# A change to a kernel

A Trainium2 kernel in raw Bass. Each change is traced through the code before it is run; then its result is given, and at the end why.

## The inputs

The reference program's inputs, by name, type and shape:

~~~text
L0_attn_x: float32 [8, 512, 128]
L0_attn_Wq: float32 [128, 128]
L0_attn_bq: float32 [128]
L0_attn_Wk: float32 [128, 128]
L0_attn_bk: float32 [128]
L0_attn_Wv: float32 [128, 128]
L0_attn_bv: float32 [128]
L0_attn_Wo: float32 [128, 128]
L0_attn_bo: float32 [128]
L0_ffn_W1: float32 [8, 128, 512]
L0_ffn_b1: float32 [8, 512]
L0_ffn_W2: float32 [8, 512, 128]
L0_ffn_b2: float32 [8, 128]
L0_ffn_Wr: float32 [128, 8]
L0_ffn_br: float32 [8]
L1_attn_Wq: float32 [128, 128]
L1_attn_Wk: float32 [128, 128]
L1_attn_Wv: float32 [128, 128]
L1_attn_Wo: float32 [128, 128]
L1_ffn_router_w: float32 [16, 128]
L1_ffn_router_b: float32 [16]
L1_ffn_w1: float32 [16, 128, 512]
L1_ffn_b1: float32 [16, 512]
L1_ffn_w2: float32 [16, 512, 128]
L1_ffn_b2: float32 [16, 128]
~~~

## The kernel

This version passes the check below. Parts that the changes do not touch are left out, as marked.

~~~python
from contextlib import ExitStack
import concourse.bass as bass
import numpy as np
from concourse import mybir
ALU = mybir.AluOpType
ACT = mybir.ActivationFunctionType
F32 = mybir.dt.float32
BF16 = mybir.dt.bfloat16
I32 = mybir.dt.int32
U32 = mybir.dt.uint32
AX_X = mybir.AxisListType.X
P = 128
D = 128
BATCHES, SEQ = 8, 512
TOKENS = BATCHES * SEQ
NT = TOKENS // P
GT = SEQ // P
NG = NT // GT
HEADS = 16
HD = D // HEADS
DFF = 512
FC = DFF // P
LN_EPS = 1e-5
CAPACITY = -(-5 * TOKENS * 2 // (4 * 16))
E0, S0 = 8, 2
E1, S1 = 16, CAPACITY // P
MOE = [dict(E=E0, S=S0, tiles=TOKENS * 2 // (S0 * P) + E0 - 1), dict(E=E1, S=S1, tiles=E1)]
assert CAPACITY == S1 * P
SLOTS = max(m["tiles"] * m["S"] * P for m in MOE)
PAIRS = 2 * TOKENS
REGION = TOKENS + S0 * P
SPARE = MOE[0]["tiles"] * S0 * P - PAIRS
ROW = D + 1
TAG = 65536.0
NEG = -3.0e38
WROW = FC * P + FC * D + FC + D
# ... lines 37 to 44 left out
GROUPS = NG * 4
# ... lines 46 to 48 left out
V_RING = 3
EARLY = 8
LATE = 16
XCHUNKS = 4
RING = 4
PAIR = 2
# ... lines 55 to 100 left out
def build(nc, x_in, cst_in, w_in, ex0_in, ex1_in, out):
# ... lines 102 to 105 left out
    with ctx:
        def sb(name, shape, dt=F32):
            return ctx.enter_context(nc.sbuf_tensor(name, shape, dt))
        def sem(name):
            return ctx.enter_context(nc.semaphore(name))
        X = sb("X", [P, NT, D])
        CST = sb("CST", [P, CN])
        WT = sb("WT", [P, WN])
        BST = sb("BST", [P, NT, 6])
        LN = sb("LN", [P, 12, NT])
        MEAN, RSTD = LN[:, 0, :], LN[:, 1, :]
        YC = sb("YC", [P, 2, 2, GT, D])
        GATE = sb("GATE", [P, 2, NT])
        XS = sb("XS", [P, 2, GT, D])
        XT = sb("XT", [P, 2, SEQ])
        PS = ctx.enter_context(nc.psum_tensor("PS", [P, 8 * 512], F32))
        def bank(n, a=0, b=512):
            return PS[:, 512 * n + a:512 * n + b]
        def cst(name):
            a, n = CL[name]
            return CST[:, a:a + n]
        def wt(name):
            a, n = WL[name]
            return WT[:, a:a + n]
        ident = cst("ident")
# ... lines 131 to 150 left out
        LG = cv([GT, E1])
        RT = [cv([GT, E1]) for _ in range(3)]
        OH = cv([2, GT, E1])
        PL = cv([2, GT, E1])
        MB = cv([2, GT, E1], BF16)
# ... lines 156 to 161 left out
        ET = cv([MOE[0]["tiles"]], I32)
# ... lines 163 to 165 left out
        TS = cv([MOE[0]["tiles"]], I32)
        CNT = cv([E0], I32)
        JT = cv([E0, 16])
        XRB = cv([2, 2, GT, ROW])
        RKB = cv([2, GT * E0])
        shared = cv.at
        XR = cv([2, NT, ROW])
        WE = cv([RING, WROW])
        XP = cv([RING, S1, ROW])
        XPT = cv([PAIR, S1 * P])
        HT = cv([PAIR, FC, S1 * P])
# ... lines 177 to 186 left out
        VA = cv([V_RING * GT, HEADS, HD + 1])
# ... lines 188 to 191 left out
        OT = cv([SEQ])
        RD = cv([GT, 4])
        AO = cv([GT, D])
        AT = cv([SEQ])
# ... lines 196 to 205 left out
        LKF = cv([2, GT, D])
        LV = cv([2, GT, D + 1])
# ... lines 208 to 210 left out
        LAO = cv([2, GT, D])
        LAT = cv([2, SEQ])
        ZERO = sb("ZERO", [P, S0, ROW])
        ones_bf = sb("ones_bf", [P, P], BF16)
        before_bf = sb("before_bf", [P, P], BF16)
        BUFS = [nc.dram_tensor("dispatched0", (E0 * REGION + SPARE, ROW), F32).ap(),
                nc.dram_tensor("dispatched1", (E1 * REGION, ROW), F32).ap()]
# ... lines 218 to 221 left out
        s_zero, s_cleared = sem("zeros_made"), sem("scratch_cleared")
        s_dve, s_pool_chain = sem("dve_step"), sem("pool_step")
        s_var, s_sd = sem("variance_ready"), sem("deviation_ready")
        s_xs, s_tr, s_xt = sem("xs_ready"), sem("xs_transposed"), sem("xt_ready")
        s_row = sem("rows_copied")
        s_batch = [sem(f"batch_dispatched{u}") for u in range(2)]
        s_stats, s_rk = sem("batch_stats_ready"), sem("ranks_copied")
# ... lines 229 to 232 left out
        s_counts, s_tiles, s_tails = sem("counts_done"), sem("tiles_ready"), sem("tails_cleared")
        s_slot, s_disp = sem("slots_ready"), sem("rows_dispatched")
        s_xp = [sem(f"tile_rows_in{r}") for r in range(RING)]
        s_we = [sem(f"expert_in{r}") for r in range(RING)]
        s_xpt, s_xpc = sem("tile_transposed"), sem("tile_copied")
        s_h, s_g = sem("hidden_done"), sem("gelu_done")
        s_y, s_yc = sem("y_done"), sem("y_copied")
# ... lines 240 to 244 left out
        s_hi, s_r1, s_mid, s_lo = sem("hi_part"), sem("rest1"), sem("mid_part"), sem("lo_part")
        s_qd = sem("qk_parts_stored")
# ... lines 247 to 252 stand in the diff
        s_va, s_fill = sem("v_copied"), sem("stack_filled")
        s_st = [sem(f"stack_in{r}") for r in range(QK_RING)]
# ... lines 255 to 257 left out
        s_m, s_mr = sem("max_scores_done"), sem("max_done")
# ... lines 259 to 268 left out
        def ffn_of(L):
            return sum(k in (FFN0, FFN1) for k in SUBLAYERS[:L])
# ... lines 271 to 273 left out
        def first_kind(f):
            return sum(k == FFN0 for k in FFNS[:f])
# ... lines 276 to 296 left out
        def batch(n):
            return 0 <= n < NG
        class Chain:
# ... lines 300 to 305 left out
            def many(self, *all_ins):
                for ins in all_ins:
                    ins.then_inc(self.s, 1)
                self.n += len(all_ins)
                self.eng.wait_ge(self.s, self.n)
        @block.sync
        def _(sp):
            xs, n = x_in.rearrange("(t p) d -> p t d", p=P), NT // XCHUNKS
            for c in range(XCHUNKS):
# ... lines 315 to 317 left out
                sp.dma_start(X[:, n * c:n * c + n, :], xs[:, n * c:n * c + n, :]).then_inc(s_x[c], 16)
            sp.wait_ge(s_zero, 1)
            for e in range(E1):
                sp.dma_start(BUFS[1][e * REGION:e * REGION + CAPACITY, :].rearrange("(p r) c -> p r c", p=P),
                             ZERO[:, 0:1, :].to_broadcast((P, S1, ROW))).then_inc(s_cleared, 16)
            for a in range(E0 * REGION, E0 * REGION + SPARE, S0 * P):
                sp.dma_start(BUFS[0][a:a + S0 * P, :].rearrange("(p r) c -> p r c", p=P),
                             ZERO[:, :, :]).then_inc(s_cleared, 16)
            def fetch(L, i, u):
                f = ffn_of(L)
                src = YK[0:PAIRS, :].rearrange("(k t p) c -> p k t c", k=2, p=P)
                if not (isinstance(i, int) and i == 0):
                    sp.wait_ge(s_comb, i * 2 + (f * NG + u - 1))
                for k in range(2):
                    sp.dma_start(YC[:, u, k], src[:, k, bass.ds(i * (2 * GT) + u * GT, GT), :])\
# ... lines 333 to 337 left out
            def moe(L):
                if L and fused(L):
                    fetches(L - 1)
                f = ffn_of(L)
# ... lines 342 to 353 stand in the diff
                        sp.wait_ge(s_batch[u], 16 * 2 * GT * (NG // 2))
                else:
                    sp.wait_ge(s_disp, 16 * 2 * NT * sum(k in (FFN0, FFN1) and not hidden_route(j)
                                                         for j, k in enumerate(SUBLAYERS[:L + 1])))
                if f == 0:
# ... lines 359 to 377 stand in the diff
                        load(i, RING + c)
                for c in range(RING * (whole + 1), tiles):
                    load(0, c)
                for r in range(RING):
                    sp.wait_ge(s_yo[r], scattered0(f + 1, r))
# ... lines 383 to 386 left out
            def attention(L):
                def store_queries(b, n):
                    sp.dma_start(QKD[b, 0, PARTS * n:PARTS * n + PARTS].rearrange("a r t -> r a t"),
# ... lines 390 to 393 left out
                def store(b):
                    sp.wait_ge(s_lo, b)
# ... lines 396 to 398 left out
                def store_first():
                    sp.wait_ge(s_lo0, 1)
# ... lines 401 to 405 left out
                def load(G):
                    b, g, r, z = G // 4, G % 4, G % QK_RING, G % HI_RING
                    q, k = [QKD[b, w].rearrange("a (d h) t -> (a d) (h t)", h=HEADS) for w in range(2)]
                    own = slice(4 * g * SEQ, 4 * (g + 1) * SEQ)
                    upper = slice((4 * g + 2) * SEQ, 4 * (g + 1) * SEQ)
                    if G >= HI_RING:
                        sp.wait_ge(s_m, 8 * (G - HI_RING) + 8)
                    if G >= QK_RING:
                        sp.wait_ge(s_e, 16 * (G - QK_RING) + 16)
                    sp.dma_start(QS[0:QK_ROWS, r].rearrange("r h t -> r (h t)"), q[:, own]).then_inc(s_st[r], 16)
                    sp.dma_start(KS[0:QK_ROWS, r].rearrange("r h t -> r (h t)"), k[:, own]).then_inc(s_st[r], 16)
                    sp.dma_start(QH[HALF:P, z].rearrange("r h t -> r (h t)"), q[0:HALF, upper]).then_inc(s_hi_in[z], 16)
                    sp.dma_start(KH[HALF:P, z].rearrange("r h t -> r (h t)"), k[0:HALF, upper]).then_inc(s_hi_in[z], 16)
# ... lines 419 to 458 left out
        def _(pool):
            nc.gpsimd.memset(ZERO[:, :, :], 0.0).then_inc(s_zero, 1)
            chain = Chain(pool, s_pool_chain)
            def moe(L):
                f = ffn_of(L)
                m, T0 = moe_of(f), TILES0[ffn_of(L)]
                S, tiles = m["S"], m["tiles"]
                buf = BUFS[0 if S == S0 else 1]
# ... lines 467 to 480 left out
                def scatter(i, c):
                    tau, r = i * RING + c, c % RING
                    pool.wait_ge(s_yc, T0 + tau + 1)
# ... lines 484 to 493 left out
            def attention(L):
                def deviations(b):
                    cols = slice(b * GT, b * GT + GT)
                    pool.wait_ge(s_st1, b + 1)
                    deviation(cols).then_inc(s_rs1, 1)
                def rotate(b):
# ... lines 500 to 502 left out
                    pool.tensor_tensor(QR[:, :, :], QF[:, :, :], QP[:, 0], ALU.subtract).then_inc(s_r1, 1)
                    pool.wait_ge(s_mid, b)
                    pool.tensor_tensor(QP[:, 2], QR[:, :, :], QP[:, 1], ALU.subtract).then_inc(s_lo, 1)
                pool.wait_ge(s_fill, 2)
# ... lines 507 to 513 stand in the diff
                        route_rows(L + 1, b - 2)
                    if batch(b + 1) and b + 1 > 0:
# ... lines 516 to 521 stand in the diff
                chain.many(pool.tensor_tensor(a[2], me, mo, ALU.add),
                           pool.tensor_tensor(a[3], me, mo, ALU.subtract),
                           pool.tensor_tensor(a[4], m2e, m2o, ALU.add))
                chain.many(pool.tensor_scalar(a[0], a[2], 0.5, None, ALU.mult),
# ... lines 526 to 528 left out
                chain(pool.tensor_scalar(a[6], a[10], 1.0 / D, LN_EPS, ALU.mult, ALU.add))
                chain(pool.tensor_tensor(a[9], a[6], a[7], ALU.pow))
                chain(pool.tensor_tensor(a[10], a[9], a[9], ALU.mult))
# ... lines 532 to 549 stand in the diff
                ins.then_inc(s_xs2, 1)
                pool.wait_ge(s_xs2, r + 1)
                pool.tensor_copy(rows[:, 1, :, 0:D], rows[:, 0, :, 0:D]).then_inc(s_row, 1)
            def route_send(L, r):
                f, u, t0, E = ffn_of(L), r % 2, r * GT, E0
                cols = slice(t0, t0 + GT)
                rows = XRB[:, u]
                w = RKB[:, u, :].rearrange("p (a b) -> p a b", a=GT)
                half = PL[:, 0, :, 0:E]
                n = NG * f + r + 1
                m_ = MB[:, u].rearrange("p a b -> p (a b)")[:, 0:GT * E].rearrange("p (a b) -> p a b", a=GT)
                pool.wait_ge(s_mask, n)
                chain(pool.tensor_tensor(half[:, 0:2], m_[:, 0:2], m_[:, 2:4], ALU.add))
                chain(pool.tensor_tensor(SUMF[:, 0:E], half[:, 0], half[:, 1], ALU.add))
                more = pool.tensor_tensor(SUM[:, 1 - u, 0:E], SUM[:, u, 0:E], SUMF[:, 0:E], ALU.add)
                if r == NG - 1:
                    more.then_inc(s_sum, 1)
                else:
                    chain(more)
                pool.wait_ge(s_rk, r + 1)
                chain(pool.tensor_tensor(w, w, cst("region")[:, 0:E].unsqueeze(1).to_broadcast((P, GT, E)), ALU.add))
                chain(pool.tensor_tensor(PL[:, :, :, 0:E], OH[:, :, :, 0:E],
                                         w.unsqueeze(1).to_broadcast((P, 2, GT, E)), ALU.mult))
                chain(pool.tensor_tensor(PL[:, :, :, 8:12], PL[:, :, :, 0:4], PL[:, :, :, 4:8], ALU.add))
                chain(pool.tensor_tensor(PL[:, :, :, 12:14], PL[:, :, :, 8:10], PL[:, :, :, 10:12], ALU.add))
                chain(pool.tensor_tensor(R1[:, 9:11, cols].unsqueeze(3), PL[:, :, :, 12:13], PL[:, :, :, 13:14],
                                         ALU.add))
                pool.tensor_copy(SLOT[:, :, cols], R1[:, 9:11, cols]).then_inc(s_slot, 1)
                pool.wait_ge(s_slot, n)
                pool.wait_ge(s_row, n)
                for j in range(GT):
                    for k in range(2):
                        pool.indirect_dma_start(BUFS[0], bass.IndirectOffsetOnAxis(ap=SLOT[:, k, t0 + j:t0 + j + 1], axis=0),
                                                rows[:, k, j, :], None).then_inc(s_batch[u], 16)
# ... lines 584 to 589 left out
        def _(act):
            def deviation(L, i=None, u=0):
# ... lines 592 to 594 left out
                elif i is not None and fused(L):
                    act.wait_ge(s_var, i * 2 + (dev0(L) + u + 1))
                    cols = bass.ds(i * (2 * GT) + u * GT, GT)
                    act.activation(LN[:, 7, cols], LN[:, 6, cols], ACT.Sqrt).then_inc(s_sd, 1)
            def transposed_group(L, i, u):
                act.wait_ge(s_tr, i * 2 + (rows0(L) + u + 1))
                act.activation(XT[:, u, :], bank(u), ACT.Copy).then_inc(s_xt, 1)
            def moe(L):
                f = ffn_of(L)
                m, T0 = moe_of(f), TILES0[ffn_of(L)]
                S, tiles = m["S"], m["tiles"]
# ... lines 606 to 609 left out
                def rows(i, u, more=True):
                    transposed_group(L, i, u)
                    act.activation(XR[:, :, bass.ds(i * 2 * GT + u * GT, GT), 0:D],
                                   XS[:, u].unsqueeze(1).to_broadcast((P, 2, GT, D)), ACT.Copy)\
                       .then_inc(s_row, 1)
                    if more:
                        deviation(L, i + 1, u)
                if not hidden_route(L):
                    for i in range(0, NG // 2 - 1):
                        rows(i, 0)
# ... lines 620 to 625 stand in the diff
                    tau, r = i * RING + c, c % RING
                    for q in range(FC):
                        act.wait_ge(s_h, tau * FC + (T0 * FC + q + 1))
                        if q == 0 and not (isinstance(i, int) and i == 0 and c < PAIR):
                            act.wait_ge(s_y, T0 + tau - (PAIR - 1))
                        act.activation(HT[:, c % PAIR, q, 0:S * P], hidden_chunk(S, q),
                                       func, bias=WE[:, r, 2 * DFF + q:2 * DFF + q + 1]).then_inc(s_g, 1)
# ... lines 633 to 640 left out
            def attention(L):
                def front_rows(b):
                    act.wait_ge(s_tr, rows0(L) + b + 1)
                    act.activation(XT[:, 0, :], bank(7), ACT.Copy).then_inc(s_xt, 1)
                def first_parts():
                    act.wait_ge(s_v0, 1)
                    act.activation(LN[:, 8, 0:GT], LN[:, 6, 0:GT], ACT.Sqrt).then_inc(s_d0, 1)
                    front_rows(0)
                    for w in range(2):
                        act.wait_ge(s_rot0, w + 1)
                        act.activation(QP[:, 0, w, :], QF[:, w, :], ACT.Copy).then_inc(s_hi0, 1)
                        act.wait_ge(s_r10, w + 1)
                        act.activation(QP[:, 1, w, :], QR[:, w, :], ACT.Copy).then_inc(s_mid0, 1)
                def high_part(b):
                    act.wait_ge(s_rot, b)
                    act.wait_ge(s_qd, STORES * b)
                    act.activation(QP[:, 0], QF[:, :, :], ACT.Copy).then_inc(s_hi, 1)
# ... lines 658 to 669 stand in the diff
                        act.wait_ge(s_av, G - 1)
                    act.activation(PT[:, G % 2, j, k, :], bank(4 + k % 2),
                                   ACT.Exp, scale=float(1.0 / np.sqrt(HD))).then_inc(s_exp, 1)
                def values(G):
# ... lines 674 to 676 left out
                    act.activation(OT[:, :], bank(6), ACT.Copy).then_inc(s_ot, 1)
                def negmax(G):
# ... lines 679 to 681 left out
                    act.activation(NMT[0:32, :], bank(7, 0, P)[0:32, :], ACT.Copy).then_inc(s_nmt, 1)
                def out_rows(b):
                    act.wait_ge(s_ap, b + 1)
                    act.activation(AT[:, :], bank(7), ACT.Copy).then_inc(s_at, 1)
                def step(G, j):
                    b, g = G // 4, G % 4
                    has_e = 0 <= G < GROUPS
                    if has_e:
                        exp(G, j, 0)
                    if j == 0 and g == 2 and batch(b - 1):
                        out_rows(b - 1)
                    if j == 1 and 0 <= G + 1 < GROUPS:
# ... lines 694 to 701 stand in the diff
                        exp(G, j, 2)
# ... lines 703 to 710 stand in the diff
                        middle_part(b + 1)
                first_parts()
                for G in range(4 - EARLY, GROUPS + LATE):
                    for j in range(4):
                        step(G, j)
            def linear(L):
                deviation(L)
                def front(i, u):
# ... lines 719 to 722 left out
                    if not (isinstance(i, int) and i == 0):
                        act.wait_ge(s_kv, n - 2)
                    act.activation(LV[:, u, :, 0:D],
                                   PS[:, 1024:2048].rearrange("p (a b) -> p a b", a=GT)[:, :, D:2 * D],
                                   ACT.Copy).then_inc(s_lv, 1)
# ... lines 728 to 758 left out
        def _(pe):
            pe.wait_ge(s_cst, 16)
            pe.wait_ge(s_wt, 16)
            def transpose_group(L, i, u):
                pe.wait_ge(s_xs, i * 2 + (rows0(L) + u + 1))
                for j in range(GT):
                    mm = pe.transpose(bank(u, P * j, P * j + P), XS[:, u, j, :], ident)
                mm.then_inc(s_tr, 1)
            def moe(L):
                f = ffn_of(L)
                m, T0 = moe_of(f), TILES0[ffn_of(L)]
                E, S, tiles = m["E"], m["S"], m["tiles"]
                wr = wt("r0" if SUBLAYERS[L] == FFN0 else "r1")
                N = S * P
                def logits(i, u):
# ... lines 774 to 776 left out
                    for j in range(GT):
                        mm = pe.matmul(bank(2 + u, E * j, E * j + E), XT[:, u, P * j:P * j + P], wr,
                                       start=True, stop=True)
                    mm.then_inc(s_lg, 1)
                def ranks(i, u):
                    pe.wait_ge(s_mask, i * 2 + (NG * f + u + 1))
                    m_ = MB[:, u].rearrange("p a b -> p (a b)")[:, 0:GT * E]
                    pe.matmul(bank(4 + u, 0, GT * E), before_bf[:, :], m_, start=True, stop=False)
                    for j in range(GT - 1):
                        pe.matmul(bank(4 + u, E * (j + 1), E * GT).rearrange("p (a b) -> p a b", b=E), ones_bf[:, :],
                                  m_[:, E * j:E * j + E].unsqueeze(1).to_broadcast((P, GT - 1 - j, E)),
                                  start=False, stop=False)
                    pe.matmul(bank(4 + u, 0, GT * E).rearrange("p (a b) -> p a b", b=E), ones_bf[:, :],
                              SUM[:, u, 0:E].unsqueeze(1).to_broadcast((P, GT, E)), start=False, stop=True)\
                      .then_inc(s_rank, 1)
# ... lines 792 to 861 left out
            def attention(L):
                def turn_front(b):
                    pe.wait_ge(s_xs, rows0(L) + b + 1)
                    for a in range(GT):
                        mm = pe.transpose(bank(7, P * a, P * a + P), XS[:, b % 2, a, :], ident)
# ... lines 867 to 872 left out
                def values_front(b):
                    for a in range(GT):
                        mm = pe.matmul(bank(7, P * a, P * a + P), XT[:, 0, P * a:P * a + P], wt("wv"),
# ... lines 876 to 893 left out
                def weigh(G, k):
# ... lines 895 to 902 left out
                    for j in range(4):
                        mm = pe.matmul(bank(6)[32 * j:32 * j + HD + 1, :], VA[:, G // 4 % V_RING * GT + k, G % 4 * 4 + j, :],
                                       PT[:, G % 2, j, k, :], start=(k == 0), stop=(k == GT - 1))
                    if k == GT - 1:
                        mm.then_inc(s_av, 1)
# ... lines 908 to 911 left out
                def turn_values(G):
                    pe.wait_ge(s_ot, G + 1)
                    for a in range(GT):
                        mm = pe.transpose(bank(7, P * a, P * a + P), OT[:, P * a:P * a + P], ident)
                    mm.then_inc(s_tp, 1)
                def turn_out(b):
                    pe.wait_ge(s_td, 4 * b + 4)
                    for a in range(GT):
                        mm = pe.transpose(bank(7, P * a, P * a + P), AO[:, a, :], ident)
                    mm.then_inc(s_ap, 1)
                def project(b):
                    pe.wait_ge(s_at, b + 1)
                    for a in range(GT):
                        mm = pe.matmul(bank(7, P * a, P * a + P), AT[:, P * a:P * a + P], wt("wo"),
# ... lines 926 to 951 stand in the diff
                    b, g = G // 4, G % 4
                    has_e, has_m, has_w = 0 <= G < GROUPS, 0 <= G + AHEAD < GROUPS, 0 <= G - 1 < GROUPS
                    if has_e:
                        if j == 0:
# ... lines 956 to 974 stand in the diff
                    if j == 1 and g == 2 and batch(b - 1):
                        pe.wait_ge(*read)
                        project(b - 1)
                        read = (s_od, b)
                    if j == 2 and g == 2 and batch(b + 2):
# ... lines 980 to 982 left out
                    if j > 0 and g == 3 and batch(b + 2):
# ... lines 984 to 995 left out
                    if j == 0 and 0 <= G + 1 < GROUPS:
# ... lines 997 to 999 left out
                    if j == 1 and 0 <= G - 2 < GROUPS:
# ... lines 1001 to 1003 left out
                    if j == 3 and g == 1 and batch(b - 1):
                        pe.wait_ge(*read)
                        turn_out(b - 1)
                        read = (s_at, b)
# ... lines 1008 to 1014 stand in the diff
                    return read
                turn_front(0)
                pe.wait_ge(s_xt, rows0(L) + 1)
                for n in range(4):
                    pe.matmul(bank(n), wt(("wq", "wqr", "wk", "wkr")[n]), XT[:, 0, :], start=True, stop=True)\
                      .then_inc(s_proj, 1)
                read = (s_xt, rows0(L) + 1)
                for G in range(4 - EARLY, GROUPS + LATE):
                    for j in range(4):
                        read = step(G, j, read)
            def linear(L):
# ... lines 1026 to 1028 left out
                def f2(i, u):
                    n = i * 2 + (u + 1)
                    pe.wait_ge(s_xt, n + rows0(L))
                    pe.matmul(bank(4), wt("lq"), XT[:, u, :], start=True, stop=True).then_inc(s_lq, 1)
                def f3(i, u):
# ... lines 1034 to 1037 left out
                    for j in range(GT):
                        mm = pe.matmul(KVb[:, j, :], XT[:, u, P * j:P * j + P], wt("lkv"), start=True, stop=True)
                    mm.then_inc(s_lk, 1)
                def b1(i, u):
# ... lines 1042 to 1045 left out
                    for j in range(GT):
                        mm = pe.matmul(bank(4, 0, D + 1), LKF[:, u, j, :], LV[:, u, j, :],
                                       start=(j == 0), stop=(j == GT - 1))
                    mm.then_inc(s_kv, 1)
                def b2(i, u):
                    n = i * 2 + (u + 1)
                    pe.wait_ge(s_bd, n)
                    for j in range(GT):
                        mm = pe.matmul(PS[:, 2560 + 256 * j:2560 + 256 * j + D + HEADS],
                                       LQF[:, u, P * j:P * j + P], BD[:, u, :], start=True, stop=True)
                    mm.then_inc(s_ln, 1)
                def b3(i, u):
                    n = i * 2 + (u + 1)
                    pe.wait_ge(s_lao, n)
                    for j in range(GT):
                        mm = pe.transpose(bank(7, P * j, P * j + P), LAO[:, u, j, :], ident)
                    mm.then_inc(s_la, 1)
                def b4(i, u):
                    n = i * 2 + (u + 1)
                    pe.wait_ge(s_lat, n)
                    for j in range(GT):
                        mm = pe.matmul(bank(7, P * j, P * j + P), LAT[:, u, P * j:P * j + P], wt("lo"),
# ... lines 1068 to 1105 left out
        def _(dve):
# ... lines 1107 to 1174 left out
                E, S, tiles = m["E"], m["S"], m["tiles"]
# ... lines 1176 to 1179 left out
                        dve.tensor_scalar(XR[:, k, :, D], cst("tokid"), tag + k * TOKENS, None, ALU.add)\
# ... lines 1181 to 1194 left out
                def choose(i, u, steps):
                    t0 = i * (2 * GT) + GT * u
                    def best(k, scores):
                        m_, i_ = r[k][:, bass.ds(t0, GT)], r[2 + k][:, bass.ds(t0, GT)]
                        steps(dve.tensor_reduce(m_, scores, AX_X, ALU.max))
                        steps(dve.tensor_tensor(w[0], scores, m_.unsqueeze(2).to_broadcast((P, GT, E)), ALU.is_equal))
                        steps(dve.tensor_tensor(w[1], w[0], every("eoff"), ALU.mult))
                        steps(dve.tensor_reduce(i_, w[1], AX_X, ALU.min))
                        steps(dve.tensor_tensor(oh[k], every("eoff"), i_.unsqueeze(2).to_broadcast((P, GT, E)),
                                                ALU.is_equal))
                    n = i * 2 + (NG * f + u + 1)
                    dve.wait_ge(s_lg, n)
                    dve.tensor_tensor(lg, bank(2 + u, 0, GT * E).rearrange("p (a b) -> p a b", a=GT), rb, ALU.add)\
                       .then_inc(s_lgc, 1)
                    dve.wait_ge(s_lgc, n)
                    best(0, lg)
                    steps(dve.scalar_tensor_tensor(out=w[2], in0=oh[0], scalar=NEG, in1=lg,
                                                   op0=ALU.mult, op1=ALU.add))
                    best(1, w[2])
                    m_ = MB[:, u].rearrange("p a b -> p (a b)")[:, 0:GT * E].rearrange("p (a b) -> p a b", a=GT)
                    dve.tensor_tensor(m_, oh[0], oh[1], ALU.add).then_inc(s_mask, 1)
                    dve.wait_ge(s_mask, n)
                    steps(dve.tensor_reduce(SUMF[:, 0:E], m_.rearrange("p a b -> p b a"), AX_X, ALU.add))
                    steps(dve.tensor_tensor(SUM[:, 1 - u, 0:E], SUM[:, u, 0:E], SUMF[:, 0:E], ALU.add))
# ... lines 1219 to 1338 left out
            def attention(L):
# ... lines 1340 to 1403 left out
                def negmax(G):
                    mx = MX[:, G % 2].rearrange("p a b -> p (a b)")
                    dve.wait_ge(s_mr, 8 * G + 8)
# ... lines 1407 to 1410 left out
                    dve.scalar_tensor_tensor(out=NMF[:, 1, :], in0=mx, scalar=-1.0, in1=NMB[:, :],
                                             op0=ALU.mult, op1=ALU.subtract).then_inc(s_nmf, 1)
                def normalised(G):
# ... lines 1414 to 1416 left out
                    chain(dve.reciprocal(RD[:, :, :], sums[:, :, :, HD]))
# ... lines 1418 to 1423 left out
                def residual(b):
                    dve.wait_ge(s_op, b + 1)
                    xb = X[:, b * GT:b * GT + GT, :]
                    dve.tensor_tensor(xb, bank(7).rearrange("p (a b) -> p a b", a=GT), xb, ALU.add)\
                       .then_inc(s_od, 1)
# ... lines 1429 to 1435 stand in the diff
                    w = [RT[k][:, :, 0:E] for k in range(3)]
                    oh = [OH[:, k, :, 0:E] for k in range(2)]
                    R = [R1[:, k, cols] for k in range(4)]
                    eoff = cst("eoff")[:, 0:E].unsqueeze(1).to_broadcast((P, GT, E))
                    def largest(k, scores):
                        chain(dve.tensor_reduce(R[k], scores, AX_X, ALU.max))
                        chain(dve.tensor_tensor(w[0], scores, R[k].unsqueeze(2).to_broadcast((P, GT, E)), ALU.is_equal))
                    def first(k):
                        chain(dve.tensor_tensor(w[1], w[0], eoff, ALU.mult))
                        chain(dve.tensor_reduce(R[2 + k], w[1], AX_X, ALU.min))
                        chain(dve.tensor_tensor(oh[k], eoff, R[2 + k].unsqueeze(2).to_broadcast((P, GT, E)),
# ... lines 1447 to 1453 stand in the diff
                    if part == 1:
                        if r > 0:
                            dve.wait_ge(s_slot, n - 1)
                        first(0)
                    if part == 2:
                        chain(dve.scalar_tensor_tensor(out=w[2], in0=oh[0], scalar=NEG, in1=lg,
                                                       op0=ALU.mult, op1=ALU.add))
                        largest(1, w[2])
                    if part == 3:
                        first(1)
                        m_ = MB[:, u].rearrange("p a b -> p (a b)")[:, 0:GT * E].rearrange("p (a b) -> p a b", a=GT)
                        dve.tensor_tensor(m_, oh[0], oh[1], ALU.add).then_inc(s_mask, 1)
                def step(G, j):
                    b, g = G // 4, G % 4
                    has_m = 0 <= G + AHEAD < GROUPS
                    if j == 1 and g == 0 and batch(b + 1):
                        values_front(b + 1)
                    if j == 1 and g == 1 and batch(b + 2):
                        combine_front(b + 2, 1)
                    if j == 3 and g == 1 and batch(b + 2):
# ... lines 1474 to 1480 stand in the diff
                    if has_m:
                        maxima(G + AHEAD, j, 0)
                    if j == 1 and 0 <= G - 2 < GROUPS:
                        normalised(G - 2)
                    if has_m:
                        maxima(G + AHEAD, j, 1)
                    if j == 3 and has_m:
# ... lines 1488 to 1498 stand in the diff
                chain(dve.memset(VA[:, :, :, HD:HD + 1], 1.0))
                combine_front(0, 0)
# ... lines 1501 to 1510 left out
                for G in range(4 - EARLY, GROUPS + LATE):
# ... lines 1512 to 1586 left out
            dve.tensor_copy(before_bf[:, :], cst("before"))
# ... lines 1588 to 1645 left out
~~~

## The check

Each version is built for the chip and then run in the instruction-level simulator with its race detector on. The run must end, and the outputs must be finite and agree with the reference within bounds. A version can fail by a data race, a semaphore race, a deadlock, NaN or inf, wrong values, a read of memory that it has not written, or a refusal by the build. The simulator fills memory that was never written with NaN and refuses most reads of bytes that still belong to an earlier tile.

## Change 1, to the kernel above

~~~diff
--- before.py
+++ after.py
@@ -247,6 +247,7 @@
         s_st1, s_rs1 = sem("front_stats_ready"), sem("front_rstd_ready")
         s_xs2, s_tr2, s_xt2 = sem("batch_rows_ready"), sem("batch_rows_transposed"), sem("batch_rows_copied")
         s_av0 = sem("av_bank_cleared")
+        s_v7, s_d7 = sem("last_variance_ready"), sem("last_deviation_ready")
         s_v0, s_d0 = sem("first_variance_ready"), sem("first_deviation_ready")
         s_rot0, s_hi0, s_r10 = sem("first_half_roped"), sem("first_hi_half"), sem("first_rest1_half")
         s_mid0, s_lo0 = sem("first_mid_half"), sem("first_lo_half")
@@ -342,12 +343,28 @@
                 m, T0 = moe_of(f), TILES0[ffn_of(L)]
                 S, tiles, ex = m["S"], m["tiles"], ex_in[SUBLAYERS[L] == FFN1]
                 buf = BUFS[0 if S == S0 else 1]
+                def where(tau):
+                    if S == S0:
+                        row = sp.value_load(TS[0:1, bass.ds(tau, 1)], min_val=0, max_val=E0 * REGION + SPARE - S0 * P)
+                        e = sp.value_load(ET[0:1, bass.ds(tau, 1)], min_val=0, max_val=E0 - 1)
+                        return row, e
+                    return tau * REGION, tau
+                def rows_in(r, row):
+                    sp.dma_start(XP[:, r, 0:S, :], buf[bass.ds(row, S * P), :]
+                                 .rearrange("(j p) c -> p j c", p=P)).then_inc(s_xp[r], 16)
+                def expert_in(r, e):
+                    sp.dma_start(WE[:, r, :], ex[bass.ds(e, 1)].rearrange("o p n -> p (o n)"))\
+                      .then_inc(s_we[r], 16)
                 if S == S0:
                     sp.wait_ge(s_tiles, first_kind(f) + 1)
-                    for e in range(E0):
+                    for e in range(E0 // 2):
                         end = sp.value_load(CNT[0:1, e:e + 1], min_val=e * REGION, max_val=e * REGION + TOKENS)
                         sp.dma_start(buf[bass.ds(end, S0 * P), :].rearrange("(p r) c -> p r c", p=P),
                                      ZERO[:, :, :]).then_inc(s_tails, 16)
+                first = [where(r) for r in range(RING)]
+                for r in range(RING):
+                    expert_in(r, first[r][1])
+                if S == S0:
                     sp.wait_ge(s_tails, 16 * E0 * (first_kind(f) + 1))
                 if hidden_route(L):
                     for u in range(2):
@@ -359,19 +376,12 @@
                     sp.wait_ge(s_cleared, CLEARED)
                 def load(i, c):
                     tau, r = i * RING + c, c % RING
-                    if S == S0:
-                        row = sp.value_load(TS[0:1, bass.ds(tau, 1)], min_val=0, max_val=E0 * REGION + SPARE - S0 * P)
-                        e = sp.value_load(ET[0:1, bass.ds(tau, 1)], min_val=0, max_val=E0 - 1)
-                    else:
-                        row, e = tau * REGION, tau
-                    if not (isinstance(i, int) and i == 0 and c < RING):
-                        sp.wait_ge(s_yc, T0 + tau - (RING - 1))
-                    sp.dma_start(XP[:, r, 0:S, :], buf[bass.ds(row, S * P), :]
-                                 .rearrange("(j p) c -> p j c", p=P)).then_inc(s_xp[r], 16)
-                    sp.dma_start(WE[:, r, :], ex[bass.ds(e, 1)].rearrange("o p n -> p (o n)"))\
-                      .then_inc(s_we[r], 16)
-                for c in range(RING):
-                    load(0, c)
+                    row, e = where(tau)
+                    sp.wait_ge(s_yc, T0 + tau - (RING - 1))
+                    rows_in(r, row)
+                    expert_in(r, e)
+                for r in range(RING):
+                    rows_in(r, first[r][0])
                 whole = tiles // RING - 1
                 for i in range(0, whole):
                     for c in range(RING):
@@ -507,7 +517,7 @@
                 pool.wait_ge(s_st1, 1)
                 chain(pool.memset(LN[:, 7, :], -0.5))
                 chain(pool.memset(SUM[:, 0], 0.0))
-                for b in range(-EARLY // 4, NG + 4):
+                for b in range(-EARLY // 4, NG + 1):
                     if batch(b - 4):
                         route_send(L + 1, b - 4)
                     if batch(b - 2):
@@ -516,6 +526,10 @@
                         rotate(b + 1)
                     if batch(b + 2) and b + 2 > 0:
                         deviations(b + 2)
+                route_send(L + 1, NG - 3)
+                route_send(L + 1, NG - 2)
+                route_tags(L + 1, NG - 1)
+                route_send(L + 1, NG - 1)
             def deviation(cols):
                 me, m2e, mo, m2o = [BST[:, cols, k] for k in (1, 2, 4, 5)]
                 a = [LN[:, k, cols] for k in range(12)]
@@ -532,18 +546,20 @@
                 chain(pool.tensor_tensor(a[11], a[10], a[6], ALU.mult))
                 chain(pool.tensor_scalar(a[10], a[11], -0.5, 1.5, ALU.mult, ALU.add))
                 return pool.tensor_tensor(a[1], a[9], a[10], ALU.mult)
+            def route_tags(L, r):
+                f, u, cols = ffn_of(L), r % 2, slice(r * GT, r * GT + GT)
+                if r >= 2:
+                    pool.wait_ge(s_batch[u], 16 * 2 * GT * (r // 2))
+                for k in range(2):
+                    chain(pool.tensor_scalar(XRB[:, u, k, :, D], cst("tokid")[:, cols],
+                                             TAG * (f + 1) + k * TOKENS, None, ALU.add))
             def route_rows(L, r):
                 f, u, t0 = ffn_of(L), r % 2, r * GT
                 cols = slice(t0, t0 + GT)
                 rows = XRB[:, u]
                 pool.wait_ge(s_stats, r + 1)
                 chain(deviation(cols))
-                if r >= 2:
-                    pool.wait_ge(s_batch[u], 16 * 2 * GT * (r // 2))
-                for k in range(2):
-                    pool.tensor_scalar(rows[:, k, :, D], cst("tokid")[:, cols], TAG * (f + 1) + k * TOKENS, None,
-                                       ALU.add).then_inc(s_pool_chain, 1)
-                    chain.n += 1
+                route_tags(L, r)
                 for j in range(GT):
                     ins = pool.tensor_scalar(rows[:, 0, j, 0:D], X[:, t0 + j, :], MEAN[:, t0 + j:t0 + j + 1],
                                              RSTD[:, t0 + j:t0 + j + 1], ALU.subtract, ALU.mult)
@@ -620,6 +636,12 @@
                         rows(i, 1)
                     rows(NG // 2 - 1, 0, False)
                     rows(NG // 2 - 1, 1, False)
+                if S == S0:
+                    act.wait_ge(s_tiles, first_kind(f) + 1)
+                    for e in range(E0 // 2, E0):
+                        end = act.value_load(CNT[0:1, e:e + 1], min_val=e * REGION, max_val=e * REGION + TOKENS)
+                        act.dma_start(BUFS[0][bass.ds(end, S0 * P), :].rearrange("(p r) c -> p r c", p=P),
+                                      ZERO[:, :, :]).then_inc(s_tails, 16)
                 act.wait_ge(s_gap, f + 1)
                 act.activation(R1[:, 5, :], R1[:, 4, :], ACT.Exp).then_inc(s_ex, 1)
                 def gelus(i, c):
@@ -658,12 +680,20 @@
                 def middle_part(b):
                     act.wait_ge(s_r1, b)
                     act.activation(QP[:, 1], QR[:, :, :], ACT.Copy).then_inc(s_mid, 1)
-                def batch_rows(r):
+                def batch_rows(r, n=7):
                     act.wait_ge(s_tr2, r + 1)
-                    act.activation(XT[:, 1, :], bank(7), ACT.Copy).then_inc(s_xt2, 1)
-                def ranks(r):
+                    act.activation(XT[:, 1, :], bank(n), ACT.Copy).then_inc(s_xt2, 1)
+                def ranks(r, n=7):
                     act.wait_ge(s_rank, NG * ffn_of(L + 1) + r + 1)
-                    act.activation(RKB[:, r % 2, :], bank(7, 0, GT * E0), ACT.Copy).then_inc(s_rk, 1)
+                    act.activation(RKB[:, r % 2, :], bank(n, 0, GT * E0), ACT.Copy).then_inc(s_rk, 1)
+                def last_deviation():
+                    cols = slice((NG - 1) * GT, NG * GT)
+                    act.wait_ge(s_v7, 1)
+                    act.activation(LN[:, 8, cols], LN[:, 6, cols], ACT.Sqrt).then_inc(s_d7, 1)
+                def last_rows():
+                    rows = XRB[:, (NG - 1) % 2]
+                    act.wait_ge(s_xs2, NG)
+                    act.activation(rows[:, 1, :, 0:D], rows[:, 0, :, 0:D], ACT.Copy).then_inc(s_row, 1)
                 def exp(G, j, k):
                     act.wait_ge(s_e, 16 * G + 4 * j + k + 1)
                     if k == 0 and j == 0 and G >= 2:
@@ -694,8 +724,14 @@
                         negmax(G + 1)
                     if has_e:
                         exp(G, j, 1)
-                    if j == 0 and g == 0 and batch(b - 3):
+                    if j == 0 and g == 0 and batch(b - 3) and b - 3 != NG - 2:
                         ranks(b - 3)
+                    if j == 1 and G == GROUPS:
+                        batch_rows(NG - 2, 0)
+                    if j == 0 and G == GROUPS + 1:
+                        ranks(NG - 2, 2)
+                    if j == 2 and G == GROUPS + 2:
+                        last_deviation()
                     if j == 3 and g == 2 and batch(b + 2):
                         front_rows(b + 2)
                     if has_e:
@@ -703,8 +739,10 @@
                         exp(G, j, 3)
                     if j == 3 and 0 <= G - 1 < GROUPS:
                         values(G - 1)
-                    if j == 2 and g == 1 and batch(b - 2):
+                    if j == 2 and g == 1 and batch(b - 2) and b - 2 != NG - 2:
                         batch_rows(b - 2)
+                        if b - 2 == NG - 1:
+                            last_rows()
                     if j == 0 and g == 0 and batch(b + 1) and b + 1 > 0:
                         high_part(b + 1)
                     if j == 1 and g == 0 and batch(b + 1) and b + 1 > 0:
@@ -926,26 +964,26 @@
                                        start=True, stop=True)
                     mm.then_inc(s_op, 1)
                 fr = ffn_of(L + 1)
-                def turn_rows(r):
+                def turn_rows(r, n=7):
                     pe.wait_ge(s_xs2, r + 1)
                     for a in range(GT):
-                        mm = pe.transpose(bank(7, P * a, P * a + P), XRB[:, r % 2, 0, a, 0:D], ident)
+                        mm = pe.transpose(bank(n, P * a, P * a + P), XRB[:, r % 2, 0, a, 0:D], ident)
                     mm.then_inc(s_tr2, 1)
-                def route_logits(r):
+                def route_logits(r, n=7):
                     pe.wait_ge(s_xt2, r + 1)
                     for a in range(GT):
-                        mm = pe.matmul(bank(7, E0 * a, E0 * a + E0), XT[:, 1, P * a:P * a + P], wt("r0"),
+                        mm = pe.matmul(bank(n, E0 * a, E0 * a + E0), XT[:, 1, P * a:P * a + P], wt("r0"),
                                        start=True, stop=True)
                     mm.then_inc(s_lg, 1)
-                def route_ranks(r):
+                def route_ranks(r, n=7):
                     pe.wait_ge(s_mask, NG * fr + r + 1)
                     m_ = MB[:, r % 2].rearrange("p a b -> p (a b)")[:, 0:GT * E0]
-                    pe.matmul(bank(7, 0, GT * E0), before_bf[:, :], m_, start=True, stop=False)
+                    pe.matmul(bank(n, 0, GT * E0), before_bf[:, :], m_, start=True, stop=False)
                     for a in range(GT - 1):
-                        pe.matmul(bank(7, E0 * (a + 1), E0 * GT).rearrange("p (a b) -> p a b", b=E0), ones_bf[:, :],
+                        pe.matmul(bank(n, E0 * (a + 1), E0 * GT).rearrange("p (a b) -> p a b", b=E0), ones_bf[:, :],
                                   m_[:, E0 * a:E0 * a + E0].unsqueeze(1).to_broadcast((P, GT - 1 - a, E0)),
                                   start=False, stop=False)
-                    pe.matmul(bank(7, 0, GT * E0).rearrange("p (a b) -> p a b", b=E0), ones_bf[:, :],
+                    pe.matmul(bank(n, 0, GT * E0).rearrange("p (a b) -> p a b", b=E0), ones_bf[:, :],
                               SUM[:, r % 2, 0:E0].unsqueeze(1).to_broadcast((P, GT, E0)), start=False, stop=True)\
                       .then_inc(s_rank, 1)
                 def step(G, j, read):
@@ -956,19 +994,26 @@
                             pe.wait_ge(s_nmi[G % QK_RING], 32 * (G // QK_RING + 1))
                         scores(G, j, 0)
                         scores(G, j, 1)
+                    if j == 0 and G == GROUPS:
+                        pe.wait_ge(s_mr, 8 * GROUPS)
+                        turn_rows(NG - 2, 0)
+                    if j == 2 and G == GROUPS:
+                        route_logits(NG - 2, 1)
                     if has_w:
                         weigh(G - 1, j)
+                    if j == 0 and G == GROUPS + 1:
+                        route_ranks(NG - 2, 2)
                     if has_e:
                         scores(G, j, 2)
                     if j == 1 and g == 0 and batch(b + 1):
                         pe.wait_ge(*read)
                         values_front(b + 1)
                         read = (s_va, b + 2)
-                    if j == 2 and g == 1 and batch(b - 2):
+                    if j == 2 and g == 1 and batch(b - 2) and b - 2 != NG - 2:
                         pe.wait_ge(*read)
                         turn_rows(b - 2)
                         read = (s_xt2, b - 1)
-                    if j == 0 and g == 2 and batch(b - 2):
+                    if j == 0 and g == 2 and batch(b - 2) and b - 2 != NG - 2:
                         pe.wait_ge(*read)
                         route_logits(b - 2)
                         read = (s_lgc, NG * fr + b - 1)
@@ -1008,7 +1053,7 @@
                     if j == 3 and g == 2 and batch(b + 2):
                         project_front(b + 2, 0)
                         read = (s_rope, 4 * (b + 2) + 1)
-                    if j == 3 and g == 3 and batch(b - 2):
+                    if j == 3 and g == 3 and batch(b - 2) and b - 2 != NG - 2:
                         pe.wait_ge(*read)
                         route_ranks(b - 2)
                         read = (s_rk, b - 1)
@@ -1429,7 +1474,25 @@
                     dve.wait_ge(s_od, b + 1)
                     chain(dve.tensor_tensor(xb, xb, wt("bo").unsqueeze(1).to_broadcast((P, GT, D)), ALU.add))
                     group_stats(b * GT).then_inc(s_stats, 1)
-                def choose(r, part):
+                def last_rows():
+                    b, u = NG - 1, (NG - 1) % 2
+                    a = [LN[:, k, b * GT:b * GT + GT] for k in range(12)]
+                    dve.wait_ge(s_stats, NG)
+                    chain.many(*[dve.bn_aggr(LN[:, 0:10:9, t], BST[:, t, :]) for t in range(b * GT, b * GT + GT)])
+                    dve.tensor_scalar(a[6], a[9], LN_EPS, None, ALU.add).then_inc(s_v7, 1)
+                    dve.wait_ge(s_d7, 1)
+                    chain(dve.reciprocal(a[9], a[8]))
+                    chain(dve.tensor_tensor(a[10], a[9], a[9], ALU.mult))
+                    chain(dve.tensor_tensor(a[11], a[10], a[6], ALU.mult))
+                    chain(dve.tensor_scalar(a[10], a[11], -0.5, 1.5, ALU.mult, ALU.add))
+                    chain(dve.tensor_tensor(a[1], a[9], a[10], ALU.mult))
+                    dve.wait_ge(s_batch[u], 16 * 2 * GT * (b // 2))
+                    for j in range(GT):
+                        t = b * GT + j
+                        ins = dve.tensor_scalar(XRB[:, u, 0, j, 0:D], X[:, t, :], MEAN[:, t:t + 1], RSTD[:, t:t + 1],
+                                                ALU.subtract, ALU.mult)
+                    ins.then_inc(s_xs2, 1)
+                def choose(r, part, bk=7):
                     E, u, n = E0, r % 2, NG * ffn_of(L + 1) + r + 1
                     cols = slice(r * GT, r * GT + GT)
                     lg = LG[:, :, 0:E]
@@ -1447,7 +1510,7 @@
                                                 ALU.is_equal))
                     if part == 0:
                         dve.wait_ge(s_lg, n)
-                        dve.tensor_tensor(lg, bank(7, 0, GT * E).rearrange("p (a b) -> p a b", a=GT),
+                        dve.tensor_tensor(lg, bank(bk, 0, GT * E).rearrange("p (a b) -> p a b", a=GT),
                                           wt("rb0").rearrange("p (a b) -> p a b", a=GT), ALU.add).then_inc(s_lgc, 1)
                         dve.wait_ge(s_lgc, n)
                         largest(0, lg)
@@ -1474,7 +1537,12 @@
                         norm_front(b + 2)
                     if j == 1 and g == 2 and batch(b - 1):
                         residual(b - 1)
-                    if j == 2 and g == 2 and batch(b - 2):
+                        if b == NG:
+                            last_rows()
+                    if j == 2 and G == GROUPS:
+                        for part in range(4):
+                            choose(NG - 2, part, 1)
+                    if j == 2 and g == 2 and batch(b - 2) and b - 2 != NG - 2:
                         choose(b - 2, 1)
                     if g == 3 and batch(b + 2):
                         rope(b + 2, j)
@@ -1488,11 +1556,11 @@
                         negmax(G + AHEAD)
                     if j == 1 and g == 0 and batch(b + 2):
                         combine_front(b + 2, 0)
-                    if j == 3 and g == 1 and batch(b - 2):
+                    if j == 3 and g == 1 and batch(b - 2) and b - 2 != NG - 2:
                         choose(b - 2, 0)
-                    if j == 0 and g == 3 and batch(b - 2):
+                    if j == 0 and g == 3 and batch(b - 2) and b - 2 != NG - 2:
                         choose(b - 2, 2)
-                    if j == 2 and g == 3 and batch(b - 2):
+                    if j == 2 and g == 3 and batch(b - 2) and b - 2 != NG - 2:
                         choose(b - 2, 3)
                 dve.wait_ge(s_yc, TILES0[ffn_of(L)])
                 dve.memset(bank(6), 0.0).then_inc(s_av0, 1)
~~~

### Trace

1. The hunks, in order.
 - Semaphores: `s_v7`, `s_d7` are new.
 - SP `moe`: `where`, `rows_in`, `expert_in` are split out of `load`. Four tails stay on SP, and the first four `WE` fetches move ahead of the `s_tails`, `s_batch` and `s_disp` waits.
 - Pool: its loop ends at b = NG. Then `route_send` 5 is followed by 6, `route_tags` 7 and `route_send` 7.
 - ACT `moe`: tails 4 to 7, behind `s_tiles`.
 - ACT attention: bank arguments, `last_deviation`, `last_rows`, and batch 6 at G = 32 and 33.
 - PE: batch 6 uses banks 0, 1 and 2 behind `s_mr`.
 - DVE: `last_rows`, and `choose(6)` from bank 1.

2. Constants: NG = 8, GT = 4, GROUPS = 32, and G runs -4 to 47. Batch 6's PE and DVE routing steps previously stood at b = 8 (G 32 to 35) in bank 7; batch 7's stay at b = 9 (G 36 to 39).

3. Tails. SP runs e = 0..3 and ACT e = 4..7, each adding 16, so the sum is 128 = `16 * E0` for the first FFN0. The wait takes the full sum, so no mixture of partial DMA increments can meet it. A tail covers `end` to `end + 256`, and `end` is at most e*REGION + 4096, so it ends at most at the next region. `act.value_load` reads `CNT` after its own `s_tiles` wait. `ZERO` is only read. An ACT-issued DMA is a legal hardware-generated one.

4. Can ACT hang at `s_tiles`? It now comes before `s_gap` and the Exp that raises `s_ex`. If the producer of `s_tiles` waited for `s_ex` first, this would be a cycle. The producer is in left-out lines; tile tables come from counts, and the Exp from scores, so nothing printed makes one need the other.

5. First loads on SP. `where(0..3)` reads `TS` and `ET` after `s_tiles`, as before. `load` now starts at c >= RING in both callers, so the unconditional `s_yc` wait is T0 + 1 at tau = 4, the value the old condition gave. The first `rows_in` still follows tails and dispatch. `s_xp[r]` and `s_we[r]` each still get one 16 per tile.

6. Early `WE` writes. After an earlier FFN, SP has passed `sp.wait_ge(s_yo[r], ...)`, so the old experts are consumed. For FFN0 after attention, `s_tiles` follows the last routing, which follows `residual(7)` and thus `s_op`, so the shared attention buffers are finished. For S1 after linear attention, SP's `moe` has no wait at all before `expert_in`, where `s_disp` used to cover it. `WE` starts in the shared area after `XR`: 2*32*129*4 = 33,024 bytes; it occupies 4*1156*4 = 18,496 bytes. Linear buffers may share that area. The four printed ones total 4096 + 4128 + 4096 + 4096 = 16,416 bytes, but their starting offset and the other names are left out. No overlap can be shown, so this stays a risk.

7. Pool's last trips. At b = 8: `route_send(4)`, `route_rows(6)`, no rotation; then sends 5, 6, tags 7, send 7. `route_rows(6)` waits for `s_stats` 7, given by `residual(6)` at G = 30, and `s_batch[0]` 384 = sends 0, 2, 4. The removed b = 9..11 trips held exactly send 5, rows 7, send 6, send 7. `chain` now waits for each tag write, which is only stricter.

8. Batch 6, transposes. PE at G = 32 j = 0 waits for `s_mr` 256, which is 8 for each of 32 groups, so every maximum has been read from the score banks. `turn_rows(6, 0)` waits for `s_xs2` 7 and raises `s_tr2` to 7. ACT at j = 1 copies bank 0 into `XT[:, 1]`. Does that overwrite what `route_logits(5)` reads? PE ran it at G = 30, and matmuls complete in order, so `s_tr2` 7 covers it.

9. Batch 6, deadlock question. PE j = 1 turns values of group 30, with bank 7 last read by ACT's `ranks(5)`; ACT does that at G = 32 j = 0, before `batch_rows(6, 0)`. DVE's normalisation of group 30 is at j = 1, ahead of `choose` at j = 2. PE's `route_logits(6, 1)` needs only `s_xt2` 7. `choose` part 1 needs `s_slot` n - 1, raised by send 5; send 5 needs `s_rk` 6, from that same ACT step, and mask 5 from G = 31. Every arrow points to an earlier program point: no cycle.

10. Batch 6, ranks. PE at G = 33 j = 0 waits for `s_mask` n, writes bank 2 and reads `SUM[:, 0]`. That was written in send 5, which `choose` waited for through `s_slot`. ACT `ranks(6, 2)` overwrites `RKB[:, 0]`, last used by send 4, earlier still. The first matmul has `start=True`, so stale accumulation bits of the bank are cleared.

11. The bank 7 relay without batch 6: group 31 values, then `turn_out(7)` leaving `(s_at, 8)`, `project(7)` leaving `(s_od, 8)`, then `turn_rows(7)` leaving `(s_xt2, 8)`. The removed entries leave no reader unwaited, since their reads moved to banks 0 to 2.

12. Batch 7 rows. `bn_aggr` writes `LN[:, 0:10:9, t]`, rows 0 and 9: mean and variance. DVE forms `a[6]` and raises `s_v7`; ACT at G = 34 j = 2 takes the root into `a[8]`. ACT's earlier step there, `out_rows(7)`, is what `project(7)` needs, so ACT is not held behind it. Reciprocal and one Newton step give `a[1]`, each through `chain`.

13. `XRB[:, 1]` reuse: DVE waits for `s_batch[1]` 384, sends 1, 3, 5, before writing. Pool's tags write column D while DVE writes 0:D, disjoint bytes. ACT copies after `s_xs2` 8 and raises `s_row`. Could that replace Pool's own seventh `s_row`? DVE passed send 5, which Pool issues after row copy 6 and after later chained work; strict Pool queue order puts copy 6 first. Send 7 then waits for `s_row` n, covering both halves.

14. `choose(7)`, logits and ranks keep bank 7 and G = 37 to 40; `batch_rows(7)` runs before `last_rows` on ACT, needing only PE's transpose from the same `s_xs2`. That closes.

15. Weighing: the attention tail is closed throughout. The riskiest new access is the unguarded `expert_in` for S1; `s_yo` closes it against an earlier FFN, but against linear only a hidden layout can. The hidden `s_tiles` order is second. No printed line shows a failure, so the forecast is a pass, with a data race as the main alternative.

Verdict before the run: it passes the check (chance of passing: 66 in 100).

### Result

The version failed with a data race.

~~~text
RaceCondition: Single-core race (core 0)
READ(ZERO) without proper synchronization with prior op WRITE(ZERO) which is Pool instruction #5, but this READ is only synchronized with Pool instructions through #4. The current op is SDMA packets on HWDGE queue of Activation (qActDynamicHW) engines 0,1,2,3,4,5,6,7,8,9,10,11,12,13,14,15 (#0 on engine 0).
Prior Instruction I-3016 :  PL Memset out=[dt.float32@ZERO_set:[[258, 128], [1, 258]]] mode=Const constant=0  update:S[zeros_made]++1
Current Instruction I-5687 : ACT DMACopy out=[dt.float32@dispatched0_set:R[Activation_tmp_5685][[258, 128], [1, 258]], R64[Activation_bcreg1_lo:Activation_bcreg1_hi]] in=[dt.float32@ZERO_set:[[258, 128], [1, 258]], R64[Activation_bcreg1_lo:Activation_bcreg1_hi]] queue=qActDynamicHW mode=Copy oob_is_err=True cce_op=AluOpType.bypass single_packet=False ant_dge_precooked=True  update:S[tails_cleared]+=16
~~~

## Trying a fix

The message sets an ACT DMACopy that reads `ZERO` (I-5687, adding to `tails_cleared`) against Pool's Memset of `ZERO` (I-3016), which adds 1 to `zeros_made`. The Memset is Pool instruction #5; the read is ordered only after Pool instructions through #4. The change moved tails 4 to 7 to ACT: its new loop waits for `s_tiles` and then starts DMAs from `ZERO`. `sp.wait_ge(s_zero, 1)` orders SP alone and `s_tiles` does not carry the Memset's completion to ACT. Step 3 saw that `ZERO` is only read there, but not who had written it. A repair can make ACT wait for `s_zero` before its first tail. No other printed ACT line reads `ZERO`, and SP's reads follow SP's own wait.

~~~diff
--- before.py
+++ after.py
@@ -639,4 +639,5 @@
                 if S == S0:
                     act.wait_ge(s_tiles, first_kind(f) + 1)
+                    act.wait_ge(s_zero, 1)
                     for e in range(E0 // 2, E0):
                         end = act.value_load(CNT[0:1, e:e + 1], min_val=e * REGION, max_val=e * REGION + TOKENS)
~~~

The Memset gives the only printed increment of `s_zero`, at Pool's start, so the wait for 1 counts exactly it and cannot block ACT; all four tails follow in ACT's program order. No count or space changes. What remains is what this first fault may have hidden: the early `expert_in` calls for S1, which no longer stand behind `s_disp` and might meet linear buffers in the shared area, and the new routing of batches 6 and 7. A pass is more likely than not. Chance of passing: 80 in 100.

The patched version passed the check.

The run confirms that ACT's tail reads of `ZERO` lacked one wait and that `act.wait_ge(s_zero, 1)` supplies it; the patched version was not run on a chip. The patch cures the fault and gives up no part of the change. It is not the only possible repair: ordering ACT's first tail after the Memset through another semaphore, for example one raised by SP after its own wait for `s_zero`, would also serve. The pass reports no fault at the early `expert_in` for S1, but no run tested that hunk alone. That `s_tiles` does not carry the Memset rests partly on its left-out producer, though the message bears it out.

## Why change 1 failed

The deciding rule comes from the message: a DMA that reads a tile that another engine wrote must be ordered after the completion of that tile's write, by waits that reach the engine issuing the DMA, either directly or through other semaphores. Before the change all tails were issued by SP, behind its `sp.wait_ge(s_zero, 1)`, and that wait protected them.

ACT also waits on later Pool work, such as `s_r1`. Likely that earned no credit because ACT's tails in the first FFN0 come before attention, where ACT waits for `s_r1`.

Whether a chip would suffer is unclear and not run. The Trainium skill's TensorE page calls GPSIMD a strict FIFO per Q7 core, which suggests that the early memset is long finished. Its GPSIMD page says that consecutive Pool instructions are no barrier between cores.

The trace in hindsight. Step 3 failed. It wrote "`ZERO` is only read" and checked `CNT`, the `s_tails` sum and the legality of an ACT DMA, but not whether the tile's writer was ordered before ACT. The printed memset line and SP's guard showed what to look for, and the added ACT block printed no such wait.

Step 15 called the unguarded `expert_in` for S1 the riskiest new access. The patched version keeps that code unchanged, and its run reported no fault there. The sentence "No printed line shows a failure" in the same step was false: the added ACT block read `ZERO` with no printed wait that orders it after the Memset.

Step 13 also closed on "strict Pool queue order puts copy 6 first". Send 5 names no wait for copy 6, so this took copy 6's completion from queue order and the completion of later Pool work. The patched version has those lines too, and no fault was reported. The `s_batch[1]` count of 384 recounts correctly as three sends of 128.

To carry over. When DMA reads move to another issuing engine, list the semaphore waits that the old engine had made earlier, one-time setup waits included, and check, for each buffer that the DMAs read or write, that the new engine makes them too or is ordered after the same work through other waits.
